# A change to a kernel

A Trainium2 kernel in Tile for eight cores. Each change is traced through the code before it is run; then its result is given, and at the end why.

## The inputs

From the reference program:

~~~python
kernel_name = 'mk_flamingo_gated_d1_seqx_r2_3557a7'
~~~

The reference program's inputs, by name, type and shape, before any split over the cores:

~~~text
x: bfloat16 [16, 512, 512]
ctx_1024: bfloat16 [16, 512, 512]
g_xattn: bfloat16 [1]
g_ffn: bfloat16 [1]
L0_xattn_Wq: bfloat16 [512, 1024]
L0_xattn_Wk: bfloat16 [512, 1024]
L0_xattn_Wv: bfloat16 [512, 1024]
L0_xattn_Wo: bfloat16 [1024, 512]
L0_ffn_W_r: bfloat16 [512, 512]
L0_ffn_W_k: bfloat16 [512, 512]
L0_ffn_W_v: bfloat16 [512, 512]
L0_ffn_mu_r: bfloat16 [512]
L0_ffn_mu_k: bfloat16 [512]
~~~

## The kernel

This version passes the check below.

~~~python
from concourse import mybir
import concourse.bass as bass
from concourse.libnrt import PhysicalAddress, get_dma_mask_from_physical, logical_to_physical_core_id
F32 = mybir.dt.float32
BF = mybir.dt.bfloat16
I32 = mybir.dt.int32
AF = mybir.ActivationFunctionType
ALU = mybir.AluOpType
B = 2
S = 512
D = 512
H = 16
NP = 8
VW = 66
EPS = 1e-5
CLAMP = 60.0
SUM_LO, SUM_HI = 1e-18, 1e25
def input_shard_spec():
    ax = ("core_a", "core_b", "hbm")
    return {"x": (ax, None, None), "ctx_1024": (ax, None, None)}
def kernel(tc, ins, outs):
    nc = tc.nc
    out = outs[0]
    x_d, c_d = ins["x"], ins["ctx_1024"]
    groups = [list(range(8))]
    with (
        tc.sbuf_pool(name="const", bufs=1) as cst,
        tc.sbuf_pool(name="work", bufs=2) as wk,
        tc.sbuf_pool(name="recv", bufs=1) as rp,
        tc.psum_pool(name="ps_s", bufs=2) as ps_s,
        tc.psum_pool(name="ps_m", bufs=2) as ps_m,
        tc.psum_pool(name="ps_o", bufs=1) as ps_o,
        tc.psum_pool(name="ps_t", bufs=1) as ps_t,
    ):
        x_sb = [cst.tile([128, 4, D], BF, name=f"x{b}") for b in range(B)]
        c_sb = [wk.tile([128, 4, D], BF, name="raw", bufs=3) for b in range(B)]
        wq = cst.tile([128, 4, 1024], BF, name="wq")
        wk_ = cst.tile([128, 4, 1024], BF, name="wk_")
        wv = cst.tile([128, 4, 1024], BF, name="wv")
        wo = cst.tile([128, 8, D], BF, name="wo")
        wfrT = cst.tile([128, 4, 4, 128], BF, name="wfrT")
        wfkT = cst.tile([128, 4, 4, 128], BF, name="wfkT")
        wfvT = cst.tile([128, 4, 4, 128], BF, name="wfvT")
        def load_act(dst, src, b, lo=0, hi=4):
            nc.sync.dma_start(out=dst[:, lo:hi, :],
                              in_=src[b].rearrange("(t p) d -> p t d", p=128)[:, lo:hi, :])
        def load_w(dst, name, lo=None, hi=None):
            src = ins[name].rearrange("(c p) n -> p c n", p=128)
            if lo is None:
                nc.sync.dma_start(out=dst[:], in_=src)
            else:
                nc.sync.dma_start(out=dst[:, :, lo:hi], in_=src[:, :, lo:hi])
        load_act(c_sb[0], c_d, 0, 0, 2)
        load_act(c_sb[0], c_d, 0, 2, 4)
        load_w(wk_, "L0_xattn_Wk", 0, 256)
        load_act(x_sb[0], x_d, 0)
        load_w(wk_, "L0_xattn_Wk", 256, 512)
        load_w(wq, "L0_xattn_Wq", 0, 512)
        load_w(wv, "L0_xattn_Wv", 0, 512)
        load_w(wk_, "L0_xattn_Wk", 512, 1024)
        load_w(wq, "L0_xattn_Wq", 512, 1024)
        load_w(wv, "L0_xattn_Wv", 512, 1024)
        mu = cst.tile([128, 2, 4], BF, name="mu")
        g_raw = cst.tile([128, 2], BF, name="g_raw")
        wfk = wk.tile([128, 4, D], BF, name="raw", bufs=3)
        load_w(wfk, "L0_ffn_W_k")
        load_act(c_sb[1], c_d, 1)
        load_act(x_sb[1], x_d, 1)
        load_w(wo, "L0_xattn_Wo")
        nc.sync.dma_start(out=mu[:, 0, :], in_=ins["L0_ffn_mu_r"].rearrange("(c p) -> p c", p=128))
        nc.sync.dma_start(out=mu[:, 1, :], in_=ins["L0_ffn_mu_k"].rearrange("(c p) -> p c", p=128))
        nc.sync.dma_start(out=g_raw[:, 0:1], in_=ins["g_xattn"][:].partition_broadcast(128))
        nc.sync.dma_start(out=g_raw[:, 1:2], in_=ins["g_ffn"][:].partition_broadcast(128))
        wfr = wk.tile([128, 4, D], BF, name="raw", bufs=3)
        load_w(wfr, "L0_ffn_W_r")
        wfv = wk.tile([128, 4, D], BF, name="raw", bufs=3)
        load_w(wfv, "L0_ffn_W_v")
        ident = cst.tile([128, 128], BF, name="ident")
        nc.gpsimd.memset(ident[:], 1.0)
        nc.gpsimd.affine_select(ident[:], ident[:], [[-1, 128]], ALU.is_equal, 0.0,
                                base=0, channel_multiplier=1)
        power = cst.tile([128, 4], F32, name="power")
        nc.gpsimd.memset(power[:], -0.5)
        vaug = [cst.tile([128, 4, H, VW], BF, name=f"vaug{b}") for b in range(B)]
        nc.gpsimd.memset(vaug[0][:, :, :, 64:66], 1.0)
        band = cst.tile([128, 2, 384], BF, name="band")
        nc.gpsimd.memset(band[:], 8.0 * CLAMP)
        for lo, sgn in ((0, -1), (256, 1)):
            blk = band[:, :, lo:lo + 128]
            nc.gpsimd.affine_select(blk, blk, [[0, 2], [sgn, 128]], ALU.is_ge, -16384.0,
                                    base=0, channel_multiplier=-sgn)
        nc.gpsimd.memset(vaug[1][:, :, :, 64:66], 1.0)
        every = [rp.tile([128, 7, D], BF, name=f"every{i}") for i in range(3)]
        every += [rp.tile([128, 7, D // 2], BF, name=f"half{i}") for i in range(2)]
        for e in every:
            nc.gpsimd.memset(e[:].rearrange("p r d -> p (r d)").bitcast(F32), 0.0)
        ones = cst.tile([128, 128], BF, name="ones")
        nc.gpsimd.memset(ones[:], 1.0)
        flags = cst.tile([128, 8, 4], F32, name="flags")
        flag = cst.tile([128, 1], I32, name="flag")
        mub = cst.tile([128, 2, 4, 128], BF, name="mub")
        gt = cst.tile([128, 2], F32, name="gt")
        mu32 = cst.tile([128, 4], F32, name="mu32")
        rcs = cst.tile([128, 32, 4], F32, name="rcs")
        def small_consts():
            nc.scalar.activation(gt[:], g_raw[:], AF.Tanh)
            nc.gpsimd.tensor_scalar(gt[:, 1:2], gt[:, 1:2], 0.5, None, ALU.mult)
            for p in range(3, NP):
                nc.gpsimd.tensor_scalar(wo[:, p, :], wo[:, p, :], gt[:, 0:1], None, ALU.mult)
            nc.gpsimd.tensor_copy(mu32[:], mu[:, 0, :])
            nc.gpsimd.tensor_copy(mub[:], mu[:].unsqueeze(3).to_broadcast([128, 2, 4, 128]))
        def gate_ops():
            for p in range(3):
                yield nc.vector.tensor_scalar(wo[:, p, :], wo[:, p, :], gt[:, 0:1], None, ALU.mult)
        def rstd_ops(var, n, res):
            h = wk.tile([128, n], F32, name=f"nv{n}", bufs=3)
            y = wk.tile([128, n], F32, name=f"ny{n}", bufs=4)
            res.append(y)
            nc.gpsimd.tensor_scalar(h[:], var, EPS, None, ALU.add)
            yield nc.gpsimd.tensor_tensor(y[:], h[:], power[:, 0:n], ALU.pow)
        def transpose_block(dst, src, on_act=False, wide=False):
            if wide:
                pt = ps_m.tile([128, 512], F32, name="pm")[:].bitcast(BF)
            else:
                pt = ps_t.tile([128, 512], BF, name="pt")
            for c in range(4):
                nc.tensor.transpose(pt[:, c * 128:(c + 1) * 128], src[:, c * 128:(c + 1) * 128], ident[:])
            res = pt[:, 0:512].rearrange("p (c t) -> p c t", c=4)
            if on_act:
                nc.scalar.activation(dst, res, AF.Copy)
            else:
                nc.vector.tensor_copy(dst, res)
        def stats(mv, src):
            st = wk.tile([128, 6], F32, name="st")
            nc.vector.bn_stats(st[:], src)
            nc.vector.bn_aggr(mv, st[:])
        cT = [None] * B
        xnT = [None] * B
        def flip_many(dst, srcs, pt, act, scale=None):
            for k, src in enumerate(srcs):
                for c in range(4):
                    o = k * 512 + c * 128
                    nc.tensor.transpose(pt[:, o:o + 128], src[:, c * 128:(c + 1) * 128], ident[:])
            n = len(srcs)
            res = pt.rearrange("p (t c q) -> p t c q", t=n, c=4)
            if act:
                nc.scalar.activation(dst[:, 0:act], res[:, 0:act], AF.Copy, scale=1.0 if scale is None else scale)
            if act < n:
                nc.vector.tensor_copy(dst[:, act:n], res[:, act:n])
        def flip_pair(dst, srcs, act, scale=None):
            pt = ps_m.tile([128, 512], F32, name="pm")[:].bitcast(BF)
            flip_many(dst, srcs, pt, act, scale)
        def prep_c(b, t):
            if cT[b] is None:
                cT[b] = wk.tile([128, 4, 4, 128], BF, name="cT")
            flip_pair(cT[b][:, t:t + 2], [c_sb[b][:, t + k, :] for k in range(2)], 2)
        mv4 = {}
        def prep_x_ops(b, t, g=2):
            mv = wk.tile([128, g, 2], F32, name=f"mv{g}", bufs=2)
            sts = []
            for k in range(g):
                st = wk.tile([128, 6], F32, name="st", bufs=4)
                yield nc.vector.bn_stats(st[:], x_sb[b][:, t + k, :])
                sts.append(st)
            for k in range(g):
                yield nc.vector.bn_aggr(mv[:, k, :], sts[k][:])
            res = []
            for k in range(0, g, 2):
                mvs[b, t + k] = (mv[:, k:k + 2, :], res, k)
            yield from rstd_ops(mv[:, :, 1], g, res)
        mvs = {}
        def norm_x_ops(b, t):
            mv, (rs,), o = mvs[b, t]
            xn = wk.tile([128, 2, D], BF, name="xn2")
            mvs[b, t] = xn
            for k in range(2):
                yield nc.vector.tensor_scalar(xn[:, k, :], x_sb[b][:, t + k, :], mv[:, k, 0:1], rs[:, o + k:o + k + 1],
                                              ALU.subtract, ALU.mult)
        def prep_x(b, t, act=1):
            if xnT[b] is None:
                xnT[b] = wk.tile([128, 4, 4, 128], BF, name="xnT")
            xn = mvs.pop((b, t))
            flip_pair(xnT[b][:, t:t + 2], [xn[:, k, :] for k in range(2)], act)
        def transpose_weight(raw, dst, t, scale=None, act=2):
            flip_pair(dst[:, t:t + 2], [raw[:, t + k, :] for k in range(2)], act, scale)
        def proj_v(b, t, n):
            pm = ps_m.tile([128, 512], F32, name="pm")
            for c in range(4):
                nc.tensor.matmul(pm[:], lhsT=cT[b][:, t, c, :],
                                 rhs=wv[:, c, n * 512:(n + 1) * 512], start=c == 0, stop=c == 3)
            nc.scalar.activation(vaug[b][:, t, n * 8:(n + 1) * 8, 0:64],
                                 pm[:].rearrange("p (h d) -> p h d", h=8), AF.Copy)
        kT, qT = {}, {}
        def proj(dst, nm, w, src, b, p):
            pm = ps_m.tile([128, 512], F32, name="pm")
            for c in range(4):
                nc.tensor.matmul(pm[:].rearrange("p (t q) -> p t q", t=4), lhsT=w[:, c, p * 128:(p + 1) * 128],
                                 rhs=src[b][:, :, c, :],
                                 start=c == 0, stop=c == 3)
            t = wk.tile([128, S], BF, name=nm, bufs=12)
            nc.scalar.activation(t[:], pm[:], AF.Copy)
            dst[b, p] = t
        def proj_k(b, p):
            proj(kT, "kT", wk_, cT, b, p)
        def proj_q(b, p):
            proj(qT, "qT", wq, xnT, b, p)
        def kblocks(i):
            return [j for j in (i - 1, i, i + 1) if 0 <= j < 4]
        def scores(b, i, p):
            js = kblocks(i)
            w = 128 * len(js)
            k, q = kT[b, p], qT[b, p]
            sp = ps_s.tile([128, 2, 512], F32, name="sp")
            for n, j in enumerate(js):
                for h in range(2):
                    nc.tensor.matmul(sp[:, h, n * 128:(n + 1) * 128],
                                     lhsT=k[64 * h:64 * h + 64, j * 128:(j + 1) * 128],
                                     rhs=q[64 * h:64 * h + 64, i * 128:(i + 1) * 128], start=True, stop=True)
            return sp
        def clamp(b, i, p, sp):
            w = 128 * len(kblocks(i))
            sc = wk.tile([128, 2, 384], F32, name="sc", bufs=3)
            off = 128 if i == 0 else 0
            nc.vector.scalar_tensor_tensor(sc[:, :, 0:w], sp[:, :, 0:w], -8.0 * CLAMP,
                                           band[:, :, off:off + w], ALU.max, ALU.min)
            return sc
        def expo(b, i, p, sc):
            w = 128 * len(kblocks(i))
            PT = wk.tile([128, 2, 384], BF, name="PT", bufs=4)
            nc.scalar.activation(PT[:, :, 0:w], sc[:, :, 0:w], AF.Exp, scale=0.125)
            return PT
        ons, pos, ots = {}, {}, {}
        def attend(b, i, p, PT):
            js = kblocks(i)
            r = b * 4 + i
            if p == 0:
                ons[r] = wk.tile([128, 1024], BF, name="on", bufs=2)
            if p % 2 == 0:
                pos[r] = ps_o.tile([128, 4, 65], F32, name="po")
            po = pos[r]
            for h in range(2):
                for n, j in enumerate(js):
                    nc.tensor.matmul(po[:, 2 * (p % 2) + h, :], lhsT=PT[:, h, n * 128:(n + 1) * 128],
                                     rhs=vaug[b][:, j, 2 * p + h, 0:65],
                                     start=n == 0, stop=n == len(js) - 1)
        def recip(b, i, p):
            r = b * 4 + i
            nc.vector.reciprocal(rcs[:, r * 4 + p // 2, :].unsqueeze(2), pos[r][:, :, 64:65])
        def scale(b, i, p):
            r = b * 4 + i
            g = p // 2
            rc = rcs[:, r * 4 + g, :].unsqueeze(2)
            nc.vector.tensor_tensor(ons[r][:, g * 256:(g + 1) * 256].rearrange("p (h d) -> p h d", h=4),
                                    pos[r][:, :, 0:64], rc.to_broadcast([128, 4, 64]), ALU.mult)
        def flip_on(r, half):
            if half == 0:
                ots[r] = wk.tile([128, 8, 128], BF, name="ot", bufs=2)
            transpose_block(ots[r][:, 4 * half:4 * half + 4, :], ons[r][:, 512 * half:512 * half + 512], on_act=True)
        x1s = {}
        x2T = {}
        mixed, kss, sgs = {}, {}, {}
        def out_proj(b, t, part=(0, 8)):
            r = b * 4 + t
            if part[0] == 0:
                pms[r] = ps_m.tile([128, 512], F32, name="pm")
            for p in range(*part):
                nc.tensor.matmul(pms[r][:], lhsT=ots[r][:, p, :], rhs=wo[:, p, :],
                                 start=p == 0, stop=p == NP - 1)
        pms, xns = {}, {}
        def norm2_ops(b, t):
            r = b * 4 + t
            x1 = wk.tile([128, D], F32, name="x1", bufs=3)
            x1s[r] = x1
            yield nc.vector.tensor_tensor(x1[:], pms.pop(r)[:], x_sb[b][:, t, :], ALU.add)
            st = wk.tile([128, 6], F32, name="st", bufs=4)
            yield nc.vector.bn_stats(st[:], x1[:])
            mv = wk.tile([128, 2], F32, name="mv1", bufs=4)
            yield nc.vector.bn_aggr(mv[:], st[:])
            res = []
            yield from rstd_ops(mv[:, 1:2], 1, res)
            xn = wk.tile([128, D], BF, name="xn", bufs=2)
            xns[r] = xn
            yield nc.vector.tensor_scalar(xn[:], x1[:], mv[:, 0:1], res[0][:], ALU.subtract, ALU.mult)
        def turn(b, t):
            r = b * 4 + t
            x2 = wk.tile([128, 4, 130], BF, name="x2T", bufs=2)
            if t == 0:
                nc.gpsimd.memset(x2[:, :, 0:2], 0.0)
            else:
                nc.vector.tensor_copy(x2[:, :, 0:2], x2T[r - 1][:, :, 128:130])
            transpose_block(x2[:, :, 2:130], xns.pop(r)[:], on_act=True, wide=r >= 4)
            x2T[r] = x2
        def mix_ops(b, t):
            r = b * 4 + t
            cur = x2T[r][:, :, 2:130]
            prv = x2T[r][:, :, 1:129]
            df = wk.tile([128, 4, 128], BF, name="df", bufs=2)
            yield nc.vector.tensor_tensor(df[:], cur, prv, ALU.subtract)
            xr = wk.tile([128, 4, 128], BF, name="xr", bufs=2)
            xk = wk.tile([128, 4, 128], BF, name="xk", bufs=2)
            if r >= 5:
                yield nc.vector.tensor_tensor(xk[:], df[:], mub[:, 1], ALU.mult)
                yield nc.vector.tensor_tensor(xk[:], xk[:], prv, ALU.add)
            else:
                nc.gpsimd.tensor_tensor(xk[:], df[:], mub[:, 1], ALU.mult)
                nc.gpsimd.tensor_tensor(xk[:], xk[:], prv, ALU.add)
            nc.gpsimd.tensor_tensor(xr[:], df[:], mub[:, 0], ALU.mult)
            nc.gpsimd.tensor_tensor(xr[:], xr[:], prv, ALU.add)
            mixed[r] = (xr, xk)
        def ffn_k(b, t):
            xr, xk = mixed[b * 4 + t]
            pk = ps_m.tile([128, 512], F32, name="pm")
            for n in range(4):
                for c in range(4):
                    nc.tensor.matmul(pk[:, n * 128:(n + 1) * 128], lhsT=wfkT[:, n, c, :],
                                     rhs=xk[:, c, :], start=c == 0, stop=c == 3)
            ks = wk.tile([128, 512], BF, name="ks")
            ka = wk.tile([128, 512], F32, name="ka", bufs=1)
            nc.scalar.activation(ka[:], pk[:], AF.Relu)
            nc.scalar.activation(ks[:], ka[:], AF.Square)
            kss[b * 4 + t] = ks
        def ffn_r(b, t):
            xr, xk = mixed[b * 4 + t]
            pr = ps_m.tile([128, 512], F32, name="pm")
            for c in range(4):
                nc.tensor.matmul(pr[:].rearrange("p (t q) -> p t q", t=4), lhsT=xr[:, c, :], rhs=wfrT[:, :, c, :],
                                 start=c == 0, stop=c == 3)
            sg = wk.tile([128, D], F32, name="sg")
            nc.scalar.activation(sg[:], pr[:], AF.Tanh, scale=0.5)
            sgs[b * 4 + t] = sg
        def ffn_v(b, t):
            ks = kss.pop(b * 4 + t)
            pv = ps_m.tile([128, 512], F32, name="pm")
            for c in range(4):
                nc.tensor.matmul(pv[:].rearrange("p (t q) -> p t q", t=4), lhsT=ks[:, c * 128:(c + 1) * 128],
                                 rhs=wfvT[:, :, c, :], start=c == 0, stop=c == 3)
            pms[b * 4 + t] = pv
        def finish_ops(b, t):
            sg, pv = sgs.pop(b * 4 + t), pms.pop(b * 4 + t)
            x1 = x1s[b * 4 + t]
            if t < 3:
                yield nc.vector.scalar_tensor_tensor(sg[:], sg[:], 1.0, pv[:], ALU.add, ALU.mult)
                y = wk.tile([128, D], BF, name="y")
                ys[b * 4 + t] = y
                yield nc.gpsimd.tensor_tensor(y[:], sg[:], x1[:], ALU.add)
                return
            y = wk.tile([128, D], BF, name="y")
            ys[b * 4 + t] = y
            eng = nc.vector if b else nc.gpsimd
            for h in range(2):
                cols = slice(h * 256, h * 256 + 256)
                yield nc.vector.scalar_tensor_tensor(sg[:, cols], sg[:, cols], 1.0, pv[:, cols], ALU.add, ALU.mult)
                yield eng.tensor_tensor(y[:, cols], sg[:, cols], x1[:, cols], ALU.add)
        ys = {}
        outv = out.rearrange("(r b) s d -> b s r d", r=8)
        def gather(cc, b, t, y):
            rows = slice(t * 128, (t + 1) * 128)
            parts = [(t, 0, D)] if t < 3 else [(3, 0, 256), (4, 256, 512)]
            if t == 3:
                nc.scalar.dma_start(out=outv[b, rows, 0, :], in_=y[:])
            for arm in tc.SwitchCoreId([mybir.EngineType.Pool, mybir.EngineType.SP], n=256):
                first = arm.logical - arm.logical % 8
                phys = [logical_to_physical_core_id(first + r, arm.node_id_4, trn_type="TRN2") for r in range(8)]
                masks = [get_dma_mask_from_physical(p, phys[0]) for p in phys]
                r = arm.logical % 8
                if r:
                    to = PhysicalAddress.from_phys(phys[0])
                    for n, lo, hi in parts:
                        cc.remote_dma(every[n][:, r - 1, :], y[:, lo:hi], remote_sem=cc.sems[n], pid=to.pnc,
                                      routing_id=to.rid, dma_engine_mask=masks[r])
                else:
                    if t == 0:
                        cc.wait_entry_barrier(synchronizes=[e[:] for e in every])
                    inc = sum(bin(m).count("1") for m in masks[1:])
                    for n, lo, hi in parts:
                        cc.wait_inc(cc.sems[n], inc, acquire=[every[n][:]])
                    if t < 3:
                        nc.sync.dma_start(out=outv[b, rows, 0, :], in_=y[:])
                    for n, lo, hi in parts:
                        nc.sync.dma_start(out=outv[b, rows, 1:8, lo:hi], in_=every[n][:])
        mine = cst.tile([128, 4], F32, name="mine")
        def check_sums():
            ext = wk.tile([128, 2], F32, name="ext", bufs=1)
            sums = rcs[:].rearrange("p a b -> p (a b)")
            yield nc.vector.tensor_reduce(ext[:, 0:1], sums, mybir.AxisListType.X, ALU.max)
            yield nc.vector.tensor_reduce(ext[:, 1:2], sums, mybir.AxisListType.X, ALU.min)
            yield nc.vector.tensor_scalar(ext[:, 0:1], ext[:, 0:1], 1.0 / SUM_LO, None, ALU.is_gt)
            yield nc.vector.scalar_tensor_tensor(mine[:], ext[:, 1:2].to_broadcast([128, 4]), 1.0 / SUM_HI,
                                           ext[:, 0:1].to_broadcast([128, 4]), ALU.is_lt, ALU.add)
        def share_flag(cc):
            cc.remote_dma_broadcast_einops(flags[:], mine[:], remote_sem=cc.sems[5], repeat="R p f -> S p R f")
        def gathers():
            for b in range(B):
                yield
                shared = [e[:] for e in every] + ([flags[:]] if b else [])
                with tc.collective(replica_groups=groups, shared_outs=shared, sems=5 + b,
                                   stream=f"post{b}") as cc:
                    for t in range(4):
                        if t:
                            yield
                        if b and t == 1:
                            share_flag(cc)
                        gather(cc, b, t, ys.pop(b * 4 + t))
                        if b and t == 3:
                            cc.wait_inc(cc.sems[5], 16, acquire=[flags[:]])
            yield
        gath = gathers()
        next(gath)
        NU = 64
        units = [(r // 4, r % 4, p) for r in range(8) for p in range(NP)]
        Z, M, ends = {}, {}, set()
        def put(where, n, *fs):
            where.setdefault(n, []).extend(fs)
        def micro(n, gen, plan):
            for k, count in enumerate(plan):
                put(M, n + k, *[lambda: next(gen, None)] * count)
        def warm(k):
            pt = ps_t.tile([128, 512], BF, name="pt")
            for _ in range(k):
                nc.tensor.transpose(pt[:, 0:128], ident[:], ident[:])
        last = {}
        def flip_half(dst, src, pt, act):
            for c in range(2):
                nc.tensor.transpose(pt[:, c * 128:(c + 1) * 128], src[:, c * 128:(c + 1) * 128], ident[:])
            res = pt[:, 0:256].rearrange("p (c t) -> p c t", c=2)
            if act:
                nc.scalar.activation(dst, res, AF.Copy)
            else:
                nc.vector.tensor_copy(dst, res)
        def last_out(lo, hi):
            for p in range(lo, hi):
                nc.tensor.matmul(x1s[7], lhsT=ots[7][:, p, :], rhs=wo[:, p, :], start=False, stop=p == NP - 1)
        def last_rounds():
            u, v = units[62:64]
            turn(1, 2)
            x1 = x1s[7] = ps_s.tile([128, 2, 512], F32, name="sp")[:, 0, :]
            spare = ps_s.tile([128, 2, 512], F32, name="sp")
            turned = spare[:, 0, :].bitcast(BF)
            ots[7] = wk.tile([128, 8, 128], BF, name="ot", bufs=2)
            flip_many(ots[7][:, 0:4, :].unsqueeze(1), [ons[7][:, 0:512]], spare[:, 1, 0:256].bitcast(BF), 1)
            nc.tensor.matmul(x1, lhsT=ident[:], rhs=x_sb[1][:, 3, :], start=True, stop=False)
            attend(*u, PTs.pop(u))
            attend(*v, PTs.pop(v))
            flip_half(ots[7][:, 4:6, :], ons[7][:, 512:768], ps_t.tile([128, 512], BF, name="pt"), True)
            mix6 = mix_ops(1, 2)
            next(mix6)
            recip(*v)
            scale(*v)
            next(mix6)
            last_out(0, 2)
            flip_half(ots[7][:, 6:8, :], ons[7][:, 768:1024], turned, False)
            last_out(2, 8)
            for _ in mix6:
                pass
            for _ in finish_ops(1, 1):
                pass
            ffn_k(1, 2)
            ffn_r(1, 2)
            x2 = wk.tile([128, 4, 130], BF, name="x2T", bufs=2)
            nc.vector.tensor_copy(x2[:, :, 0:2], x2T[6][:, :, 128:130])
            for _ in check_sums():
                pass
            st = wk.tile([128, 6], F32, name="st", bufs=4)
            nc.vector.bn_stats(st[:], x1)
            mv = wk.tile([128, 2], F32, name="mv1", bufs=4)
            nc.vector.bn_aggr(mv[:], st[:])
            res = []
            for _ in rstd_ops(mv[:, 1:2], 1, res):
                pass
            next(gath)
            xn = wk.tile([128, D], BF, name="xn", bufs=2)
            for h in range(2):
                cols = slice(h * 256, h * 256 + 256)
                nc.vector.tensor_scalar(xn[:, cols], x1[:, cols], mv[:, 0:1], res[0][:], ALU.subtract, ALU.mult)
            for h in range(2):
                flip_half(x2[:, 2 * h:2 * h + 2, 2:130], xn[:, h * 256:h * 256 + 256],
                          turned if h else ps_t.tile([128, 512], BF, name="pt"), False)
            ffn_v(1, 2)
            df = wk.tile([128, 4, 128], BF, name="df", bufs=2)
            xr = wk.tile([128, 4, 128], BF, name="xr", bufs=2)
            xk = wk.tile([128, 4, 128], BF, name="xk", bufs=2)
            halves = [slice(0, 2), slice(2, 4)]
            prvs = [x2[:, cs, 1:129] for cs in halves]
            for cs, prv in zip(halves, prvs):
                nc.vector.tensor_tensor(df[:, cs], x2[:, cs, 2:130], prv, ALU.subtract)
            for cs in halves:
                nc.vector.tensor_tensor(xk[:, cs], df[:, cs], mub[:, 1, cs], ALU.mult)
            for cs, prv in zip(halves, prvs):
                nc.vector.tensor_tensor(xk[:, cs], xk[:, cs], prv, ALU.add)
            for c in range(4):
                nc.scalar.activation(xr[:, c], df[:, c], AF.Copy, scale=mu32[:, c:c + 1])
            sg, x1b = sgs.pop(6), x1s[6]
            y = ys[6] = wk.tile([128, D], BF, name="y")
            nc.vector.scalar_tensor_tensor(sg[:], sg[:], 1.0, pms.pop(6)[:], ALU.add, ALU.mult)
            nc.gpsimd.tensor_tensor(y[:, 0:256], sg[:, 0:256], x1b[:, 0:256], ALU.add)
            nc.vector.tensor_tensor(xr[:], xr[:], x2[:, :, 1:129], ALU.add)
            nc.vector.tensor_tensor(y[:, 256:512], sg[:, 256:512], x1b[:, 256:512], ALU.add)
            next(gath)
            ks = wk.tile([128, 512], BF, name="ks")
            ka = wk.tile([128, 512], F32, name="ka", bufs=1)
            for h, pk in enumerate((ps_m.tile([128, 512], F32, name="pm"), spare[:, 1, :])):
                cols = slice(h * 256, h * 256 + 256)
                for n in range(2):
                    for c in range(4):
                        nc.tensor.matmul(pk[:, n * 128:(n + 1) * 128], lhsT=wfkT[:, 2 * h + n, c, :],
                                         rhs=xk[:, c, :], start=c == 0, stop=c == 3)
                nc.scalar.activation(ka[:, cols], pk[:, 0:256], AF.Relu)
            for h in range(2):
                cols = slice(h * 256, h * 256 + 256)
                nc.vector.tensor_tensor(ks[:, cols], ka[:, cols], ka[:, cols], ALU.mult)
            sg = wk.tile([128, D], F32, name="sg")
            parts = [slice(0, 256), slice(256, 512)]
            for h, cols in enumerate(parts):
                pr = ps_m.tile([128, 512], F32, name="pm")[:, 0:256]
                for c in range(4):
                    nc.tensor.matmul(pr.rearrange("p (t q) -> p t q", t=2), lhsT=xr[:, c, :],
                                     rhs=wfrT[:, 2 * h:2 * h + 2, c, :], start=c == 0, stop=c == 3)
                nc.scalar.activation(sg[:, cols], pr, AF.Tanh, scale=0.5)
            y = ys[7] = wk.tile([128, D], BF, name="y")
            pvs = [ps_m.tile([128, 512], F32, name="pm")[:, 0:256], spare[:, 0, 0:256]]
            for h, pv in enumerate(pvs):
                for c in range(4):
                    nc.tensor.matmul(pv.rearrange("p (t q) -> p t q", t=2), lhsT=ks[:, c * 128:(c + 1) * 128],
                                     rhs=wfvT[:, 2 * h:2 * h + 2, c, :], start=c == 0, stop=c == 3)
            for cols, pv in zip(parts, pvs):
                nc.vector.scalar_tensor_tensor(sg[:, cols], sg[:, cols], 1.0, pv, ALU.add, ALU.mult)
                nc.vector.tensor_tensor(y[:, cols], sg[:, cols], x1[:, cols], ALU.add)
            next(gath)
        L = lambda f, *a: (lambda: f(*a))
        K, Q, V = (lambda b, p: L(proj_k, b, p)), (lambda b, p: L(proj_q, b, p)), (lambda b, t, h: L(proj_v, b, t, h))
        W = lambda raw, dst, t, act=2: L(transpose_weight, raw, dst, t, gt[:, 1:2] if raw is wfv else None, act)
        plan = {
            0: (Q(0, 2), Q(0, 3), K(0, 4), Q(0, 4)),
            1: (K(0, 5), Q(0, 5), V(0, 0, 1)),
            2: (K(0, 6), Q(0, 6), K(0, 7), Q(0, 7)),
            3: (V(0, 1, 1), V(0, 2, 0), L(prep_c, 1, 0), L(prep_c, 1, 2), small_consts),
            4: (V(0, 2, 1), L(prep_x, 1, 0, 0), L(prep_x, 1, 2, 2), W(wfk, wfkT, 0)),
            5: (W(wfk, wfkT, 2, 0), K(1, 0)),
            6: (V(0, 3, 0), W(wfr, wfrT, 0, 0)),
            7: (V(0, 3, 1), W(wfr, wfrT, 2, 0), K(1, 1)),
            8: (W(wfv, wfvT, 0), Q(1, 0), Q(1, 1), W(wfv, wfvT, 2)),
            9: (K(1, 2), Q(1, 2)),
            10: (K(1, 3), Q(1, 3)),
            12: (K(1, 4), Q(1, 4)),
            13: (K(1, 5), Q(1, 5), V(1, 0, 0)),
            14: (V(1, 1, 0),),
            15: (K(1, 6),),
            16: (Q(1, 6), K(1, 7)),
            17: (Q(1, 7), V(1, 0, 1)),
            18: (V(1, 1, 1),),
            19: (V(1, 2, 0),),
            20: (V(1, 2, 1),),
            23: (V(1, 3, 0),),
            24: (V(1, 3, 1),),
        }
        for d, work in plan.items():
            put(Z, d, *work)
        micro(1, prep_x_ops(1, 0), (12,))
        micro(2, norm_x_ops(1, 0), (2,))
        micro(2, prep_x_ops(1, 2), (12,))
        micro(3, norm_x_ops(1, 2), (2,))
        micro(5, gate_ops(), (3,))
        for r in range(8):
            b, t = r // 4, r % 4
            n = 4 * r
            if r < 7:
                Z.setdefault(n + 3, []).insert(1, L(flip_on, r, 0))
            if r < 7:
                if r >= 5:
                    n -= 1
                put(Z, n + 5, L(flip_on, r, 1))
                put(Z, n + 6, L(out_proj, b, t))
                micro(n + 7, norm2_ops(b, t), (3, 2))
            if r < 6:
                Z.setdefault(n + 9, []).insert(0, L(turn, b, t))
                micro(n + 10, mix_ops(b, t), (4,))
                if r == 5:
                    put(Z, n + 11, lambda: None, L(ffn_k, b, t))
                    put(Z, n + 12, L(ffn_r, b, t), L(ffn_v, b, t))
                else:
                    Z.setdefault(n + 11, []).extend([L(ffn_k, b, t), L(ffn_r, b, t)])
                    put(Z, n + 12, L(ffn_v, b, t))
            if r < 5:
                micro(n + 13, finish_ops(b, t), (4 if t == 3 else 2,))
                ends.add(n + 13)
        E = mybir.EngineType
        with tc.manual_schedule(engines={E.PE, E.Activation, E.DVE, E.Pool}):
            warm(24)
            cT[0] = wk.tile([128, 4, 4, 128], BF, name="cT")
            for t in (0, 2):
                pt = ps_s.tile([128, 2, 512], F32, name="sp")[:, 0, :].bitcast(BF)
                flip_many(cT[0][:, t:t + 2], [c_sb[0][:, t + k, :] for k in range(2)], pt, 2 - t)
            for _ in prep_x_ops(0, 0, 4):
                pass
            for t in (0, 2):
                for _ in norm_x_ops(0, t):
                    pass
            for p in range(4):
                proj_k(0, p)
            proj_v(0, 0, 0)
            proj_v(0, 1, 0)
            prep_x(0, 0, 2)
            prep_x(0, 2, 0)
            proj_q(0, 0)
            proj_q(0, 1)
            PTs, ahead, late = {}, [], []
            for d in range(32):
                now = units[2 * d:2 * d + 2]
                prev = units[2 * d - 2:2 * d] if d else []
                sps = [ahead.pop() if ahead else scores(*now[0]), scores(*now[1])]
                todo = list(Z.get(d, ()))
                small = list(M.get(d, ()))
                def one():
                    if small:
                        small.pop(0)()
                scs = []
                for u, sp in zip(now, sps):
                    scs.append(clamp(*u, sp))
                    while late:
                        late.pop(0)()
                    one()
                if now:
                    PTs[now[0]] = expo(*now[0], scs[0])
                if todo:
                    todo.pop(0)()
                for u in prev:
                    attend(*u, PTs.pop(u))
                if prev:
                    recip(*prev[1])
                    one()
                    scale(*prev[1])
                while small and d < 20:
                    one()
                if now:
                    PTs[now[1]] = expo(*now[1], scs[1])
                for f in [lambda: None] + todo:
                    f()
                    if 19 < d < 31 and not ahead and units[2 * d + 2][0::2] in qT:
                        ahead.append(scores(*units[2 * d + 2]))
                late = small
                if d in ends or d == 31:
                    for f in late:
                        f()
                    late = []
                if d in ends:
                    next(gath)
            last_rounds()
        bad = wk.tile([128, 1], BF, name="bad", bufs=1)
        nc.vector.tensor_reduce(bad[:], flags[:], mybir.AxisListType.XY, ALU.max)
        cnt = ps_s.tile([128, 2, 512], F32, name="sp")
        nc.tensor.matmul(cnt[:, 0, 0:1], lhsT=ones[:], rhs=bad[:], start=True, stop=True)
        nc.vector.tensor_copy(flag[:], cnt[:, 0, 0:1])
        again = nc.values_load(flag[0:1, 0:1], min_val=0, max_val=256)
        def true_max_scores(b, i, p):
            js = kblocks(i)
            w = 128 * len(js)
            k, q = kT[b, p], qT[b, p]
            sp = ps_s.tile([128, 2, 512], F32, name="sp")
            for h in range(2):
                nc.tensor.matmul(sp[:, h, 0:w], lhsT=q[64 * h:64 * h + 64, i * 128:(i + 1) * 128],
                                 rhs=k[64 * h:64 * h + 64, js[0] * 128:js[0] * 128 + w], start=True, stop=True)
            sc = wk.tile([128, 2, 384], F32, name="sc", bufs=3)
            nc.vector.tensor_copy(sc[:, :, 0:w], sp[:, :, 0:w])
            for j, sgn in ((i - 1, 1), (i + 1, -1)):
                if 0 <= j < 4:
                    lo = 0 if j < i else w - 128
                    blk = sc[:, :, lo:lo + 128]
                    nc.gpsimd.affine_select(blk, blk, [[0, 2], [sgn, 128]], ALU.is_ge, -3e38,
                                            base=0, channel_multiplier=-sgn)
            mx = wk.tile([128, 2], F32, name="mx", bufs=1)
            nc.vector.tensor_reduce(mx[:], sc[:, :, 0:w], mybir.AxisListType.X, ALU.max)
            nc.vector.tensor_scalar(mx[:], mx[:], -0.125, None, ALU.mult)
            P = wk.tile([128, 2, 384], BF, name="PT", bufs=4)
            PT = wk.tile([128, 2, 384], BF, name="PT", bufs=4)
            for h in range(2):
                nc.scalar.activation(P[:, h, 0:w], sc[:, h, 0:w], AF.Exp, bias=mx[:, h:h + 1], scale=0.125)
                pt = ps_t.tile([128, 512], BF, name="pt")
                for n in range(len(js)):
                    nc.tensor.transpose(pt[:, n * 128:(n + 1) * 128], P[:, h, n * 128:(n + 1) * 128], ident[:])
                nc.vector.tensor_copy(PT[:, h, 0:w], pt[:, 0:w])
            return PT
        def drain(ops):
            for _ in ops:
                pass
        def all_again():
            for b in range(B):
                cT[b] = xnT[b] = None
                raw = wk.tile([128, 4, D], BF, name="raw", bufs=3)
                load_act(raw, c_d, b)
                c_sb[b] = raw
                for t in (0, 2):
                    prep_c(b, t)
                    drain(prep_x_ops(b, t))
                    drain(norm_x_ops(b, t))
                    prep_x(b, t)
                for p in range(NP):
                    proj_k(b, p)
                    proj_q(b, p)
                for t in range(4):
                    r = b * 4 + t
                    for p in range(NP):
                        attend(b, t, p, true_max_scores(b, t, p))
                        if p % 2:
                            recip(b, t, p)
                            scale(b, t, p)
                    flip_on(r, 0)
                    flip_on(r, 1)
                    out_proj(b, t)
                    drain(norm2_ops(b, t))
                    turn(b, t)
                    drain(mix_ops(b, t))
                    ffn_k(b, t)
                    ffn_r(b, t)
                    ffn_v(b, t)
                    drain(finish_ops(b, t))
                    y = ys.pop(r)
                    rows = slice(t * 128, (t + 1) * 128)
                    for half in range(2):
                        cols = slice(half * 256, half * 256 + 256)
                        part = wk.tile([128, 4, 128], BF, name="df", bufs=2)[:, 0:2, :].rearrange("p a b -> p (a b)")
                        nc.vector.tensor_copy(part, y[:, cols])
                        wide = wk.tile([128, 4, D], BF, name="raw", bufs=3)
                        got = wide[:].rearrange("p a d -> p (a d)").rearrange("p (r d) -> p r d", r=8)
                        with tc.collective(replica_groups=groups, shared_outs=[got], sems=1) as cc:
                            cc.remote_dma_broadcast_einops(got, part, remote_sem=cc.sems[0],
                                                           repeat="R p f -> S p R f")
                            cc.wait_inc(cc.sems[0], 16, acquire=[got])
                        nc.sync.dma_start(out=outv[b, rows, :, cols], in_=got)
        with tc.If(again > 0):
            all_again()
~~~

## The check

Each version is built for the chip and then run in the instruction-level simulator with its race detector on. The run must end, and the outputs must be finite and agree with the reference within bounds. A version can fail by a data race, a semaphore race, a deadlock, NaN or inf, wrong values, a read of memory that it has not written, or a refusal by the build. The simulator fills memory that was never written with NaN and refuses most reads of bytes that still belong to an earlier tile. Tile gives a tile its slot at its first write; tiles of one tag take their slots in the order in which the code first writes them, while other ready work may be reordered; a deadlock over slots is found when the kernel is built.

## Change 1, to the kernel above

~~~diff
--- before.py
+++ after.py
@@ -627,7 +627,8 @@
                     attend(*u, PTs.pop(u))
                 if prev:
                     recip(*prev[1])
-                    one()
+                    if d < 20:
+                        one()
                     scale(*prev[1])
                 while small and d < 20:
                     one()
@@ -638,10 +639,8 @@
                     if 19 < d < 31 and not ahead and units[2 * d + 2][0::2] in qT:
                         ahead.append(scores(*units[2 * d + 2]))
                 late = small
-                if d in ends or d == 31:
-                    for f in late:
-                        f()
-                    late = []
+                while late and (d == 31 or (d in ends and (d - 13) // 4 not in ys)):
+                    late.pop(0)()
                 if d in ends:
                     next(gath)
             last_rounds()
~~~

### Trace

1. The diff, hunk by hunk.
 - Hunk 1: the `one()` between `recip` and `scale` runs only when `d < 20`. It moves entries of `M[d]`; no tag, bank or semaphore is named.
 - Hunk 2: `late` was emptied at every `d in ends` and at 31. It is now emptied at 31, or in `ends` only while `(d - 13) // 4 not in ys`. This touches what is issued before `next(gath)`, hence tag "y" (`bufs=2`), and `sg`, `x1`, `every`.

2. The tables. `ends` is filled with `n + 13` for r < 5, before any decrement of n, so it is {13, 17, 21, 25, 29}, and `(d - 13) // 4` gives r = 0..4. That index matches the key `ys[b * 4 + t]`. From d = 20 the entries are: M[20] norm2 r=3 ×2; M[21] finish r=2 ×2; M[22] mix r=3 ×4; M[23] norm2 r=4 ×3; M[24] norm2 r=4 ×2; M[25] finish r=3 ×4 (plan `4 if t == 3 else 2`); M[26] mix r=4 ×4, norm2 r=5 ×3; M[27] norm2 r=5 ×2; M[29] finish r=4 ×2, mix r=5 ×4; M[30] norm2 r=6 ×3; M[31] norm2 r=6 ×2.

3. First trips, d = 13 and 17. `while small and d < 20: one()` empties `small`, so both finish calls have run and `late` is empty. `next(gath)` pops complete tiles. Nothing changes here.

4. d = 20 and 21. Each clamp iteration calls `one()`, giving two calls per d. M[20] and M[21] hold two entries each, so both are consumed. For r=2 (`t < 3`) the second call sets `ys[2]` and issues the whole `y` add. The gather at 21 gets a full tile.

5. Question at d = 22 to 24: does a deferred operation arrive after its reader? Mix for r=3 does its work in two calls (one yield, then the Pool operations and the end), so the remaining two are `next(gen, None)` on an exhausted generator. At 23, norm2 r=4 runs two and leaves `bn_aggr` in `late`; at 24 `while late: late.pop(0)()` precedes the first `one()`, so `bn_aggr`, rstd and the normalisation keep their order, and `turn(1, 0)` comes at 25. These close.

6. d = 25, r = 3, b = 0, t = 3. `finish_ops` takes the branch past `return`: it runs `y = wk.tile([128, D], BF, name="y")` and `ys[b * 4 + t] = y` before its first yield. Four yields follow: columns 0:256 multiply on Vector, 0:256 add on Pool, 256:512 multiply, 256:512 add. The two clamp calls perform the first two. Hunk 1 skips the third call because 25 is not below 20, and the `d < 20` loop does not run. So `late` holds two entries, the entire second half.

7. Does hunk 2 flush them? `d in ends` is true, but `(25 - 13) // 4` is 3, and 3 is in `ys` since the first call. The condition is false, so `late` stays at two. Presence of the key says the tile was created, not that it was filled.

8. `next(gath)` then runs the t = 3 body: `gather(cc, 0, 3, ys.pop(3))`. It issues `nc.scalar.dma_start(out=outv[b, rows, 0, :], in_=y[:])` over all 512 columns, and on r > 0 `cc.remote_dma(... y[:, lo:hi] ...)` for 0:256 and 256:512. Writers of columns 256:512 are issued only at d = 26 by `while late`, later in program order. Tile orders the later write behind the read, so the DMA reads first; no wait can supply the bytes.

9. What those bytes hold: tag "y" has two slots, and the tiles so far are r = 0, 1, 2, 3. The fourth reuses a slot of an earlier `y`, taken at its first write (Pool add, columns 0:256). Columns 256:512 of 2-byte elements, bytes 512 to 1023 per partition, still belong to that earlier row. The simulator refuses such a read, so stale values would not reach the comparison.

10. Remaining places. At 29 the two finish calls for r=4 complete a `t = 0` tile, and mix r=5 slides to the first clamp of 30, before `ffn_k(1, 1)`, which sits behind a `lambda: None` in Z[30]. At 30 one norm2 r=6 call slides to 31, ahead of its successors; `turn(1, 2)` is in `last_rounds`. Mix r=4 and norm2 r=5 at 26 carry over in order. All close.

11. Weighing: one fault, met on every schedule, because program order itself puts the gather's read before the second-half writes at d = 25. Rows before it are intact, and no semaphore count changed. Forecast: a read of bytes still belonging to an earlier `y` tile.

Verdict before the run: it reads memory that it has not written, or goes out of bounds (chance of passing: 3 in 100).

### Result

The version read memory that it had not written, or went out of bounds.

~~~text
concourse.bass_interp.WorkerFailure: Worker process crashed during simulation: 2 (exit code 1), 3 (exit code 1), 4 (exit code 1), 5 (exit code 1), 6 (exit code 1), 7 (exit code 1), 8 (exit code 1)
Worker 2 raised RuntimeError: Attempt to read data for sbuf tensor y_2963 (id: 271) accessed memory that's potentially conflicting with
- y_1829 (line 343, id: 207)
(The other workers' errors are in this exception's `raised`, and on stderr.)
~~~

## Trying a fix

Steps 6 to 9 found this fault. y_2963 is, by those steps, the r=3 tile that `gather(cc, 0, 3, ...)` sends before columns 256:512 are written; y_1829 (line 343) is an earlier tile. One repair is to register `ys[3]` only with its last write.

~~~diff
--- before.py
+++ after.py
@@ -346,9 +346,10 @@
                 return
             y = wk.tile([128, D], BF, name="y")
-            ys[b * 4 + t] = y
             eng = nc.vector if b else nc.gpsimd
             for h in range(2):
                 cols = slice(h * 256, h * 256 + 256)
                 yield nc.vector.scalar_tensor_tensor(sg[:, cols], sg[:, cols], 1.0, pv[:, cols], ALU.add, ALU.mult)
+                if h:
+                    ys[b * 4 + t] = y
                 yield eng.tensor_tensor(y[:, cols], sg[:, cols], x1[:, cols], ALU.add)
         ys = {}
~~~

At d = 25 key 3 is absent after the two clamp calls, so the loop pops both late entries; the second sets the key and issues the last add before `next(gath)`. At 29 key 4 is present, so mix r=5 still defers. The new risk is tag "pm": `pms[3]` now stays live across `turn(1, 0)` and `out_proj(1, 1)`. The turn's tile is released first, so two slots suffice, and the failing version held it longer and built. Chance of passing: 94 in 100.

The patched version passed the check.

The pass bears out that issuing both second-half entries before `next(gath)` removes the fault. Late registration of `ys[3]` is one repair, not the only one: the original unconditional `one()` after `recip` and unconditional flush together also issued them in time. Nor is it new that `pms[3]` is live across `turn(1, 0)`: the original made its third call only after `recip`, behind that turn, so only the stretch across `out_proj(1, 1)` is new against it. The patch cures the fault and adds no wait; what it gives up is deferral past d = 25, which the data forbid, while mix r=5 still slides from 29 to 30. `last_rounds` also sets `ys[6]` and `ys[7]` early, but nothing tests those keys, so they need no mending. The patched version was not run on a chip.

## Why change 1 failed

A reader in program order gets only what was written before it: Tile orders a later write behind an earlier read and cannot supply its bytes. That rule comes from the code's order; the refusal comes from the message. In the original kernel `if d in ends or d == 31:` flushed unconditionally. A chip would be harmed: the gather would send an earlier row's half (not run).

The trace in hindsight. Steps 6 to 8 decided it, and step 9 named the checker's complaint. The pass settles, for the checker, step 10's carried-over work at 26, 29 and 30, since the patched version still defers it and still skips the call after `recip`. The message does not say whether `nc.scalar.dma_start` or a `remote_dma` met the bytes first. Step 8 named both readers.

To carry over. When a flush of deferred generator steps is made conditional on a dictionary key, check in which step the key is set and whether every write of the tile has been issued by the end of that step, branch by branch; in the unpatched `finish_ops` the `t == 3` branch sets it in the first of four steps, before any write of `y`.
